# A change to a kernel

A Trainium2 kernel in Tile. Each change is traced through the code before it is run; then its result is given, and at the end why.

## The inputs

The reference program's inputs, by name, type and shape:

~~~text
L0_attn_x: float32 [2, 2048, 256]
L0_attn_means: float32 [8, 256]
L0_attn_prompt_weight: float32 [16, 256]
L0_attn_x_proj_weight: float32 [64, 256]
L0_attn_dt_projs_weight: float32 [256, 32]
L0_attn_dt_projs_bias: float32 [256]
L0_attn_A_logs: float32 [256, 16]
L0_attn_Ds: float32 [256]
L0_ffn_w_gate: float32 [256, 8]
L0_ffn_w1: float32 [8, 256, 512]
L0_ffn_w3: float32 [8, 256, 512]
L0_ffn_w2: float32 [8, 512, 256]
~~~

## The kernel

This version passes the check below.

~~~python
from contextlib import ExitStack
import concourse.bass as bass
import concourse.tile as tile
from concourse import mybir
from concourse._compat import with_exitstack
from concourse.ap import dram_disjoint_views
from concourse.masks import make_identity, make_upper_triangular
F32 = mybir.dt.float32
BF16 = mybir.dt.bfloat16
I32 = mybir.dt.int32
AF = mybir.ActivationFunctionType
ALU = mybir.AluOpType
AX = mybir.AxisListType
PSUM = bass.MemoryType.PSUM
DRAM = bass.MemoryType.DRAM
P = 128
CH = 512
LN_EPS = 1e-5
NORM_EPS_SQ = 1e-24
LOWEST = -3.0e38
LOG1P = (
    1.0, -0.4999989, 0.33329666, -0.24951167, 0.19661018,
    -0.15263274, 0.105329506, -0.056269526, 0.019487686, -0.0031639994,
)
@with_exitstack
def scan_moe_kernel(
    ctx: ExitStack,
    tc: tile.TileContext,
    x: bass.AP,
    means: bass.AP,
    prompt_wT: bass.AP,
    x_proj_wT: bass.AP,
    dt_wT: bass.AP,
    dt_bias: bass.AP,
    a_logs: bass.AP,
    ds_: bass.AP,
    w_gate: bass.AP,
    w_all: bass.AP,
    out: bass.AP,
):
    nc = tc.nc
    B, L, D = x.shape
    K = means.shape[0]
    NS = prompt_wT.shape[1]
    R = dt_wT.shape[0]
    E = w_gate.shape[1]
    H = w_all.shape[2] // (3 * D // P)
    J = L // P
    ND = D // P
    NH = H // P
    NCH = L // CH
    JC = CH // P
    XP = R + 2 * NS
    TS = 256
    TI = TS // P
    NT = (2 * B * L - E) // TS + E
    BJ = B * J
    assert K == E == 8 and R == 32 and L % CH == 0 and H == CH
    NQ = 4
    Q = NS // NQ
    G = P // Q
    assert Q * G == P and G == 32
    cst = ctx.enter_context(tc.tile_pool(name="cst", bufs=1))
    tok = ctx.enter_context(tc.tile_pool(name="tok", bufs=8))
    lst = ctx.enter_context(tc.tile_pool(name="lst", bufs=4))
    sml = ctx.enter_context(tc.tile_pool(name="sml", bufs=1))
    pre = ctx.enter_context(tc.tile_pool(name="pre", bufs=4))
    prep = ctx.enter_context(tc.tile_pool(name="prep", bufs=2))
    scn = ctx.enter_context(tc.tile_pool(name="scn", bufs=2))
    wts = ctx.enter_context(tc.tile_pool(name="wts", bufs=2))
    ffn = ctx.enter_context(tc.tile_pool(name="ffn", bufs=2))
    ps_s = ctx.enter_context(tc.tile_pool(name="ps_s", bufs=1, space=PSUM))
    ps_t = ctx.enter_context(tc.tile_pool(name="ps_t", bufs=2, space=PSUM))
    ps_h = ctx.enter_context(tc.tile_pool(name="ps_h", bufs=1, space=PSUM))
    ps_m = ctx.enter_context(tc.tile_pool(name="ps_m", bufs=2, space=PSUM))
    dram = ctx.enter_context(tc.tile_pool(name="dram", bufs=1, space=DRAM))
    lg_all = cst.tile([P, BJ, E], F32, name="lg_all")
    slot = [cst.tile([P, BJ], I32, name=f"slot{k}") for k in range(2)]
    tile_e = cst.tile([P, NT], I32, name="tile_e")
    line_of = [cst.tile([P, J], I32, name=f"line_of{b}") for b in range(B)]
    token_of = cst.tile([P, NT * TI], I32, name="token_of")
    first = [cst.tile([K, NCH], F32, name=f"first{b}") for b in range(B)]
    last = [cst.tile([K, NCH], F32, name=f"last{b}") for b in range(B)]
    ROWS = B * L + TS
    xn_d = dram.tile([ROWS, D], F32, name="xn")
    share_d = dram.tile([ROWS, 4], F32, name="share")
    acc_d = dram.tile([ROWS, D], F32, name="acc")
    bc_d = [
        [dram.tile([2 * NS, CH], F32, name=f"bc{b}_{c}") for c in range(NCH)] for b in range(B)
    ]
    x_rows = [x[b].rearrange("(p j) d -> p j d", j=J) for b in range(B)]
    def load_x(b: int, j0: int, pool=tok):
        xt = pool.tile([P, JC, D], F32, tag="tok", name="xt")
        nc.sync.dma_start(xt, x_rows[b][:, j0 : j0 + JC, :])
        return xt
    xts = [load_x(b, j0) for b in range(B) for j0 in range(0, J, JC)]
    ident = cst.tile([P, P], F32, name="ident")
    make_identity(nc, ident)
    before = cst.tile([P, P], F32, name="before")
    make_upper_triangular(nc, before, val=1.0, diag=False)
    ones = cst.tile([P, P], F32, name="ones")
    nc.vector.memset(ones, 1.0)
    mask = cst.tile([P, G], F32, name="mask")
    nc.vector.tensor_reduce(mask, ident.rearrange("p (t n) -> p t n", n=Q), AX.X, ALU.add)
    idx_l = cst.tile([P, BJ, K], F32, name="idx_l")
    nc.gpsimd.iota(
        idx_l, pattern=[[0, BJ], [1, K]], base=-K, channel_multiplier=0,
        allow_small_or_imprecise_dtypes=True,
    )
    BK = B * K
    idx_m = cst.tile([P, BK, J], F32, name="idx_m")
    nc.gpsimd.iota(
        idx_m.rearrange("p (b k) j -> p b k j", b=B), pattern=[[0, B], [1, K], [0, J]], base=-K,
        channel_multiplier=0, allow_small_or_imprecise_dtypes=True,
    )
    keep = cst.tile([P, BK, J], F32, name="keep")
    nc.vector.memset(keep, 1.0)
    nc.vector.memset(keep[:, :, 0:1], 0.0)
    keep2 = cst.tile([P, E, BJ], F32, name="keep2")
    nc.vector.memset(keep2, 1.0)
    nc.vector.memset(keep2[:, :, 0:1], 0.0)
    idx_t = cst.tile([P, NT], F32, name="idx_t")
    nc.gpsimd.iota(
        idx_t, pattern=[[1, NT]], base=0, channel_multiplier=0,
        allow_small_or_imprecise_dtypes=True,
    )
    idx_p = cst.tile([P, 2, P], BF16, name="idx_p")
    nc.gpsimd.iota(
        idx_p, pattern=[[0, 2], [1, P]], base=0, channel_multiplier=0,
        allow_small_or_imprecise_dtypes=True,
    )
    token = cst.tile([P, BJ], I32, name="token")
    nc.gpsimd.iota(
        token.rearrange("p (b j) -> p b j", b=B), pattern=[[L, B], [1, J]], base=1,
        channel_multiplier=J,
    )
    parts = cst.tile([P, BJ, 2], F32, name="parts")
    for i, (op, by) in enumerate(((ALU.logical_shift_right, 6), (ALU.bitwise_and, 63))):
        part = cst.tile([P, BJ], I32, name=f"part{i}")
        nc.vector.tensor_scalar(part, token, by, None, op)
        nc.vector.tensor_copy(parts[:, :, i], part)
    spare = cst.tile([P, TI], F32, name="spare")
    nc.gpsimd.iota(
        spare, pattern=[[P, TI]], base=B * L + 1, channel_multiplier=1,
        allow_small_or_imprecise_dtypes=True,
    )
    zero = cst.tile([P, D], F32, name="zero")
    nc.vector.memset(zero, 0.0)
    te8 = cst.tile([P, NT], F32, name="te8")
    at = cst.tile([K, CH], F32, name="at")
    nc.gpsimd.iota(
        at, pattern=[[1, CH]], base=0, channel_multiplier=0, allow_small_or_imprecise_dtypes=True
    )
    begins = cst.tile([K, NCH], F32, name="begins")
    nc.gpsimd.iota(
        begins, pattern=[[-CH, NCH]], base=0, channel_multiplier=0,
        allow_small_or_imprecise_dtypes=True,
    )
    mrow = sml.tile([K, D], F32, tag="mrow", name="mrow")
    nc.sync.dma_start(mrow, means)
    rhs16 = cst.tile([P, ND, G], F32, name="rhs16")
    nc.vector.memset(rhs16, 0.0)
    nc.sync.dma_start(rhs16[:, :, K : K + E], w_gate.rearrange("(h p) e -> p h e", p=P))
    pwT = cst.tile([P, ND, NS], F32, name="pwT")
    nc.sync.dma_start(pwT, prompt_wT.rearrange("(h p) s -> p h s", p=P))
    xpT = cst.tile([P, ND, XP], F32, name="xpT")
    nc.sync.dma_start(xpT, x_proj_wT.rearrange("(h p) c -> p h c", p=P))
    dtT = cst.tile([R, D], F32, name="dtT")
    nc.sync.dma_start(dtT, dt_wT)
    bias = cst.tile([P, ND], F32, name="bias")
    nc.sync.dma_start(bias, dt_bias)
    dcol = cst.tile([P, ND], F32, name="dcol")
    nc.sync.dma_start(dcol, ds_)
    na = cst.tile([P, ND, NS], F32, name="na")
    nc.sync.dma_start(na, a_logs)
    diag = cst.tile([P, ND, P], F32, name="diag")
    for h in range(ND):
        nc.vector.tensor_scalar(diag[:, h, :], ident, dcol[:, h : h + 1], None, ALU.mult)
    nc.sync.dma_start(acc_d[0 : B * L, :], x.rearrange("b l d -> (b l) d"))
    for i in range(TI):
        own = slice(B * L + i * P, B * L + (i + 1) * P)
        nc.sync.dma_start(xn_d[own, :], zero)
        nc.sync.dma_start(acc_d[own, :], zero)
        nc.sync.dma_start(share_d[own, :], zero[:, 0:4])
    def rsqrt(r, v, shape):
        s = sml.tile(shape, F32, tag="rs_s", name="rs_s")
        nc.scalar.activation(s, v, AF.Sqrt)
        nc.vector.reciprocal(r, s)
        t = sml.tile(shape, F32, tag="rs_t", name="rs_t")
        nc.vector.tensor_mul(t, v, r)
        nc.vector.tensor_mul(t, t, r)
        nc.vector.tensor_scalar(t, t, -0.5, 1.5, ALU.mult, ALU.add)
        nc.vector.tensor_mul(r, r, t)
    msq = cst.tile([K, 1], F32, name="msq")
    mjunk = sml.tile([K, D], F32, tag="mn", name="mjunk")
    nc.scalar.activation(mjunk, mrow, AF.Square, accum_out=msq)
    nc.vector.tensor_scalar_max(msq, msq, NORM_EPS_SQ)
    mr = cst.tile([K, 1], F32, name="mr")
    rsqrt(mr, msq, [K, 1])
    mn = sml.tile([K, D], F32, tag="mn", name="mn")
    nc.vector.tensor_scalar(mn, mrow, mr, None, ALU.mult)
    mT = cst.tile([P, ND, K], F32, name="mT")
    for h in range(ND):
        pt = ps_m.tile([P, 2, K], F32, tag="m", name="pt_m")
        nc.tensor.transpose(pt[:, 0, :], mn[:, h * P : (h + 1) * P], ident[:K, :K])
        nc.tensor.transpose(pt[:, 1, :], mrow[:, h * P : (h + 1) * P], ident[:K, :K])
        nc.vector.tensor_copy(rhs16[:, h, 0:K], pt[:, 0, :])
        nc.vector.tensor_copy(mT[:, h, :], pt[:, 1, :])
    cp = cst.tile([K, XP], F32, name="cp")
    nc.vector.memset(cp, 0.0)
    pc = ps_m.tile([K, NS], F32, tag="m", name="pc")
    for h in range(ND):
        nc.tensor.matmul(pc, lhsT=mT[:, h, :], rhs=pwT[:, h, :], start=h == 0, stop=h == ND - 1)
    nc.vector.tensor_copy(cp[:, R + NS :], pc)
    nc.scalar.activation(na, na, AF.Exp)
    nc.vector.tensor_scalar_mul(na, na, -1.0)
    def over(v, last_dim):
        return v.unsqueeze(2).to_broadcast([P, v.shape[1], last_dim])
    def first_of_max(v, tag):
        n = v.shape[1]
        m = sml.tile([P, n], F32, tag=f"m{tag}", name="fm_m")
        nc.vector.tensor_reduce(m, v, AX.X, ALU.max)
        c = sml.tile([P, n, K], F32, tag="fm_c", name="fm_c")
        nc.vector.tensor_tensor(c, v, over(m, K), ALU.is_equal)
        nc.vector.tensor_mul(c, c, idx_l[:, 0:n, :])
        i = sml.tile([P, n], F32, tag=f"i{tag}", name="fm_i")
        nc.vector.tensor_reduce(i, c, AX.X, ALU.min)
        return m, i
    def list_tokens(places, parts, width: int, tag: str):
        pl = ps_m.tile([P, 2, width], F32, tag="m", name="pl")
        cols = []
        for k, place in enumerate(places):
            n = place.shape[1]
            fs = []
            for what, op, by in (("lo", ALU.bitwise_and, P - 1), ("hi", ALU.logical_shift_right, 7)):
                v = sml.tile([P, n], I32, tag=f"{tag}i", name="v")
                nc.vector.tensor_scalar(v, place, by, None, op)
                f = sml.tile([P, n], F32, tag=f"{tag}{what}{k}", name="f")
                nc.vector.tensor_copy(f, v)
                fs.append(f)
            cols += [(fs, i) for i in range(n)]
        for m, ((lo, hi), i) in enumerate(cols):
            one = lst.tile([P, P], BF16, tag="one", name="one")
            nc.vector.tensor_scalar(one, idx_p[:, 0, :], lo[:, i : i + 1], None, ALU.is_equal)
            num = lst.tile([P, 2, width], BF16, tag=f"num{tag}", name="num")
            nc.vector.scalar_tensor_tensor(
                num, idx_p[:, :, 0:width], hi[:, i : i + 1],
                parts[:, i, :].unsqueeze(2).to_broadcast([P, 2, width]), ALU.is_equal, ALU.mult,
            )
            nc.tensor.matmul(
                pl.rearrange("p a q -> p (a q)"), lhsT=one, rhs=num.rearrange("p a q -> p (a q)"),
                start=m == 0, stop=m == len(cols) - 1,
            )
        hi = sml.tile([P, width], F32, tag=f"{tag}h", name="hi")
        nc.vector.tensor_scalar_mul(hi, pl[:, 0, :], 64.0)
        tokens = sml.tile([P, width], F32, tag=f"{tag}t", name="tokens")
        nc.vector.tensor_add(tokens, hi, pl[:, 1, :])
        return tokens
    sc = cst.tile([P, BJ, K], F32, name="sc")
    def normalize(b: int, xts):
        st = sml.tile([P, J, 6], F32, tag="st", name="st")
        for j in range(J):
            nc.vector.bn_stats(st[:, j, :], xts[j // JC][:, j % JC, :])
        nm = sml.tile([P, J], F32, tag="nm", name="nm")
        nc.vector.tensor_add(nm, st[:, :, 1], st[:, :, 4])
        nc.vector.tensor_scalar_mul(nm, nm, -0.5)
        df = sml.tile([P, J], F32, tag="df", name="df")
        nc.vector.tensor_sub(df, st[:, :, 1], st[:, :, 4])
        nc.vector.tensor_mul(df, df, df)
        ve = sml.tile([P, J], F32, tag="ve", name="ve")
        nc.vector.tensor_add(ve, st[:, :, 2], st[:, :, 5])
        nc.vector.scalar_tensor_tensor(df, df, D / 4.0, ve, ALU.mult, ALU.add)
        nc.vector.tensor_scalar(ve, df, 1.0 / D, LN_EPS, ALU.mult, ALU.add)
        rstd = sml.tile([P, J], F32, tag="rstd", name="rstd")
        rsqrt(rstd, ve, [P, J])
        psc = ps_h.tile([P, CH], F32, tag="h1", name="psc")
        for j0 in range(0, J, JC):
            xn = xts[j0 // JC]
            for i in range(JC):
                j = j0 + i
                nc.vector.tensor_scalar(
                    xn[:, i, :], xn[:, i, :], nm[:, j : j + 1], rstd[:, j : j + 1],
                    ALU.add, ALU.mult,
                )
            nc.sync.dma_start(
                xn_d[b * L : (b + 1) * L, :].rearrange("(p j) d -> p j d", j=J)[:, j0 : j0 + JC, :],
                xn,
            )
            xnT = prep.tile([P, ND, CH], F32, tag="dl", name="xnT")
            for h in range(ND):
                pt = ps_m.tile([P, JC, P], F32, tag="m", name="pt_x")
                for i in range(JC):
                    nc.tensor.transpose(pt[:, i, :], xn[:, i, h * P : (h + 1) * P], ident)
                nc.scalar.copy(xnT[:, h, :], pt.rearrange("p i t -> p (i t)"))
            r0 = j0 // JC * G
            for h in range(ND):
                nc.tensor.matmul(
                    psc[r0 : r0 + G, :], lhsT=rhs16[:, h, :], rhs=xnT[:, h, :],
                    start=h == 0, stop=h == ND - 1,
                )
        scT = scn.tile([P, CH], F32, tag="ht", name="scT", bufs=3)
        nc.scalar.copy(scT, psc)
        pb = ps_h.tile([P, JC, JC, G], F32, tag="h3", name="pb")
        for i in range(JC):
            nc.tensor.transpose(
                pb[:, i, :, :].rearrange("p a c -> p (a c)"), scT[:, i * P : (i + 1) * P], ident
            )
        ssq = sml.tile([P, J], F32, tag="ssq", name="ssq")
        nc.vector.tensor_mul(ssq, df, rstd)
        nc.vector.tensor_mul(ssq, ssq, rstd)
        nc.vector.tensor_scalar_max(ssq, ssq, NORM_EPS_SQ)
        rn = sml.tile([P, J], F32, tag="rn", name="rn")
        rsqrt(rn, ssq, [P, J])
        by_token = pb.rearrange("p i a c -> p a i c")
        nc.vector.tensor_tensor(
            sc[:, b * J : (b + 1) * J, :].rearrange("p (a i) k -> p a i k", i=JC),
            by_token[:, :, :, 0:K],
            over(rn, K).rearrange("p (a i) k -> p a i k", i=JC), ALU.mult,
        )
        nc.vector.tensor_copy(
            lg_all[:, b * J : (b + 1) * J, :].rearrange("p (a i) e -> p a i e", i=JC),
            by_token[:, :, :, K : K + E],
        )
    def sort_tokens():
        _, bk = first_of_max(sc, "b")
        oh = sml.tile([P, BK, J], F32, tag="oh1", name="oh")
        nc.vector.tensor_tensor(
            oh.rearrange("p (b k) j -> p b k j", b=B), idx_m.rearrange("p (b k) j -> p b k j", b=B),
            bk.rearrange("p (b j) -> p b j", b=B).unsqueeze(2).to_broadcast([P, B, K, J]),
            ALU.is_equal,
        )
        cum = sml.tile([P, BK, J], F32, tag="cum2", name="cum")
        nc.vector.tensor_tensor_scan(
            cum.rearrange("p k j -> p (k j)"), keep.rearrange("p k j -> p (k j)"),
            oh.rearrange("p k j -> p (k j)"), 0.0, ALU.mult, ALU.add,
        )
        tot = sml.tile([P, BK], F32, tag="tot", name="tot")
        nc.vector.tensor_copy(tot, cum[:, :, J - 1])
        pn = ps_m.tile([P, 2 * BK + B], F32, tag="m", name="pn")
        nc.tensor.matmul(pn[:, 0:BK], lhsT=before, rhs=tot, start=True, stop=True)
        nc.tensor.matmul(pn[:, BK : 2 * BK], lhsT=ones, rhs=tot, start=True, stop=True)
        for b in range(B):
            nc.tensor.matmul(
                pn[0:K, 2 * BK + b : 2 * BK + b + 1], lhsT=tot[:, b * K : (b + 1) * K],
                rhs=ones[:, 0:1], start=True, stop=True,
            )
        cnt = sml.tile([P, BK], F32, tag="cnt", name="cnt")
        nc.vector.tensor_copy(cnt, pn[:, BK : 2 * BK])
        base = sml.tile([P, BK], F32, tag="base", name="base")
        for b in range(B):
            own = slice(b * K, (b + 1) * K)
            nc.vector.tensor_tensor_scan(
                base[:, own], ones[:, 0:K], cnt[:, own], 0.0, ALU.mult, ALU.add
            )
        nc.vector.tensor_sub(base, base, cnt)
        nc.vector.scalar_tensor_tensor(base, base, -1.0, pn[:, 0:BK], ALU.add, ALU.add)
        cntT = sml.tile([K, B], F32, tag="cntT", name="cntT")
        nc.vector.tensor_copy(cntT, pn[0:K, 2 * BK : 2 * BK + B])
        po = ps_m.tile([K, B], F32, tag="m", name="po")
        nc.tensor.matmul(po, lhsT=before[0:K, 0:K], rhs=cntT, start=True, stop=True)
        fst = sml.tile([K, B], F32, tag="fst", name="fst")
        nc.vector.tensor_copy(fst, po)
        nc.vector.tensor_tensor(cum, cum, over(base, J), ALU.add)
        nc.vector.tensor_mul(cum, cum, oh)
        posf = sml.tile([P, BJ], F32, tag="posf", name="posf")
        nc.vector.tensor_reduce(
            posf.rearrange("p (b j) -> p b j", b=B),
            cum.rearrange("p (b k) j -> p b j k", b=B), AX.X, ALU.add,
        )
        pos = sml.tile([P, BJ], I32, tag="pos", name="pos")
        nc.vector.tensor_copy(pos, posf)
        for b in range(B):
            nc.vector.tensor_scalar(first[b], begins, fst[:, b : b + 1], None, ALU.add)
            nc.vector.tensor_scalar(last[b], first[b], cntT[:, b : b + 1], None, ALU.add)
        return pos
    def list_rows(b: int, pos):
        own = slice(b * J, (b + 1) * J)
        tokens = list_tokens([pos[:, own]], parts[:, own, :], J, "s")
        nc.vector.tensor_scalar(line_of[b], tokens, -1.0, None, ALU.add)
    def route():
        lg = lg_all
        m1, i1 = first_of_max(lg, "1")
        oh1 = sml.tile([P, BJ, E], F32, tag="oh1", name="oh1")
        nc.vector.tensor_tensor(oh1, idx_l, over(i1, E), ALU.is_equal)
        nc.vector.scalar_tensor_tensor(lg, oh1, LOWEST, lg, ALU.mult, ALU.add)
        m2, i2 = first_of_max(lg, "2")
        oh2 = sml.tile([P, BJ, E], F32, tag="oh2", name="oh2")
        nc.vector.tensor_tensor(oh2, idx_l, over(i2, E), ALU.is_equal)
        both = sml.tile([P, E, BJ], F32, tag="at", name="both")
        nc.vector.tensor_add(both.rearrange("p e j -> p j e"), oh1, oh2)
        cum = sml.tile([P, E, BJ], F32, tag="cum2", name="cum2")
        nc.vector.tensor_tensor_scan(
            cum.rearrange("p e j -> p (e j)"), keep2.rearrange("p e j -> p (e j)"),
            both.rearrange("p e j -> p (e j)"), 0.0, ALU.mult, ALU.add,
        )
        tot = sml.tile([P, E], F32, tag="tot2", name="tot2")
        nc.vector.tensor_copy(tot, cum[:, :, BJ - 1])
        pn = ps_m.tile([P, 2 * E], F32, tag="m", name="pn2")
        nc.tensor.matmul(pn[:, 0:E], lhsT=before, rhs=tot, start=True, stop=True)
        nc.tensor.matmul(pn[:, E:], lhsT=ones, rhs=tot, start=True, stop=True)
        n_i = sml.tile([P, E], I32, tag="n_i", name="n_i")
        nc.vector.tensor_scalar(n_i, pn[:, E:], float(TS - 1), None, ALU.add)
        nc.vector.tensor_scalar(
            n_i, n_i, TS.bit_length() - 1, None, ALU.logical_shift_right
        )
        nt = sml.tile([P, E], F32, tag="nt", name="nt")
        nc.vector.tensor_copy(nt, n_i)
        end = sml.tile([P, E], F32, tag="end", name="end")
        nc.vector.tensor_tensor_scan(end, ones[:, 0:E], nt, 0.0, ALU.mult, ALU.add)
        base = sml.tile([P, E], F32, tag="base2", name="base2")
        nc.vector.tensor_sub(base, end, nt)
        nc.vector.tensor_scalar(base, base, float(TS), -1.0, ALU.mult, ALU.add)
        nc.vector.tensor_add(base, base, pn[:, 0:E])
        nc.vector.tensor_tensor(cum, cum, over(base, BJ), ALU.add)
        for oh, s in ((oh1, slot[0]), (oh2, slot[1])):
            at = sml.tile([P, BJ, E], F32, tag="at", name="at_slot")
            nc.vector.tensor_mul(at, oh, cum.rearrange("p e j -> p j e"))
            sf = sml.tile([P, BJ], F32, tag="sf", name="sf")
            nc.vector.tensor_reduce(sf, at, AX.X, ALU.add)
            nc.vector.tensor_copy(s, sf)
        tokens = list_tokens(slot, parts, NT * TI, "e")
        none = sml.tile([P, NT, TI], F32, tag="none", name="none")
        nc.vector.tensor_scalar(
            none, tokens.rearrange("p (t i) -> p t i", i=TI), 0.0, None, ALU.is_equal
        )
        nc.vector.tensor_mul(none, none, spare.unsqueeze(1).to_broadcast([P, NT, TI]))
        nc.vector.scalar_tensor_tensor(
            token_of, tokens, -1.0, none.rearrange("p t i -> p (t i)"), ALU.add, ALU.add
        )
        ge = sml.tile([P, NT, E], F32, tag="ge", name="ge")
        nc.vector.tensor_tensor(
            ge, over(idx_t, E), end.unsqueeze(1).to_broadcast([P, NT, E]), ALU.is_ge
        )
        te = sml.tile([P, NT], F32, tag="te", name="te")
        nc.vector.tensor_reduce(te, ge, AX.X, ALU.add)
        nc.vector.tensor_scalar_min(te, te, float(E - 1))
        nc.vector.tensor_copy(tile_e, te)
        nc.vector.tensor_scalar(te8, te, -float(E), None, ALU.add)
        share = sml.tile([P, BJ, 4], F32, tag="share", name="share")
        nc.vector.tensor_copy(share[:, :, 0], i1)
        nc.vector.tensor_copy(share[:, :, 3], i2)
        nc.vector.tensor_sub(m2, m2, m1)
        nc.scalar.activation(m2, m2, AF.Exp)
        nc.vector.tensor_scalar_add(m1, m2, 1.0)
        nc.vector.reciprocal(m1, m1)
        nc.vector.tensor_mul(share[:, :, 1], m2, m1)
        nc.vector.tensor_sub(share[:, :, 2], m1, share[:, :, 1])
        for b in range(B):
            nc.sync.dma_start(
                share_d[b * L : (b + 1) * L, :].rearrange("(p j) c -> p j c", j=J),
                share[:, b * J : (b + 1) * J, :],
            )
    def prepare_scan(b: int, c: int):
        xs = pre.tile([P, JC, D], F32, tag="tok", name="xs")
        for i in range(JC):
            q = c * JC + i
            nc.gpsimd.indirect_dma_start(
                out=xs[:, i, :], out_offset=None, in_=xn_d,
                in_offset=bass.IndirectOffsetOnAxis(ap=line_of[b][:, q : q + 1], axis=0),
            )
        u = pre.tile([P, ND, CH], F32, tag="tok", name="u")
        for h in range(ND):
            pt = ps_m.tile([P, JC, P], F32, tag="m", name="pt_u")
            for i in range(JC):
                nc.tensor.transpose(pt[:, i, :], xs[:, i, h * P : (h + 1) * P], ident)
            nc.scalar.copy(u[:, h, :], pt.rearrange("p i t -> p (i t)"))
        member = scn.tile([K, CH], F32, tag="ht", name="member", bufs=3)
        nc.vector.tensor_scalar(member, at, first[b][:, c : c + 1], None, ALU.is_ge)
        nc.vector.scalar_tensor_tensor(
            member, at, last[b][:, c : c + 1], member, ALU.is_lt, ALU.mult
        )
        px = ps_m.tile([XP, CH], F32, tag="m", name="px")
        for h in range(ND):
            nc.tensor.matmul(px, lhsT=xpT[:, h, :], rhs=u[:, h, :], start=h == 0, stop=False)
        nc.tensor.matmul(px, lhsT=cp, rhs=member, start=False, stop=True)
        xd = prep.tile([XP, CH], F32, tag="xd", name="xd")
        nc.scalar.copy(xd, px)
        nc.sync.dma_start(bc_d[b][c], xd[R:XP, :])
        zs = []
        for q in range(NQ):
            z = scn.tile([P, CH // G, G], F32, tag=f"z{q}", name="z", bufs=1)
            rows = bc_d[b][c][NS + q * Q : NS + (q + 1) * Q, :]
            nc.sync.dma_start(
                z.rearrange("p a t -> p (a t)"),
                rows.unsqueeze(0).to_broadcast([G, Q, CH]),
            )
            nc.vector.tensor_mul(z, z, mask.unsqueeze(1).to_broadcast([P, CH // G, G]))
            zs.append(z)
        dl = prep.tile([P, ND, CH], F32, tag="dl", name="dl")
        e = pre.tile([P, ND, CH], F32, tag="tok", name="e")
        r = pre.tile([P, ND, CH], F32, tag="tok", name="r")
        for h in range(ND):
            pd = ps_m.tile([P, CH], F32, tag="m", name="pd")
            nc.tensor.matmul(
                pd, lhsT=dtT[:, h * P : (h + 1) * P], rhs=xd[0:R, :], start=True, stop=True
            )
            nc.scalar.activation(e[:, h, :], pd, AF.Abs, bias=bias[:, h : h + 1])
            nc.scalar.activation(r[:, h, :], pd, AF.Relu, bias=bias[:, h : h + 1])
        nc.scalar.activation(e, e, AF.Exp, scale=-1.0)
        nc.vector.tensor_scalar(dl, e, LOG1P[-1], None, ALU.mult)
        for k in LOG1P[-2::-1]:
            nc.vector.scalar_tensor_tensor(dl, dl, k, e, ALU.add, ALU.mult)
        nc.vector.tensor_add(dl, dl, r)
        du = prep.tile([P, ND, CH], F32, tag="du", name="du")
        nc.vector.tensor_mul(du, dl, u)
        return u, zs, dl, du
    carry = cst.tile([P, NQ, ND, Q], F32, name="carry")
    def begin_piece(b: int, c: int, u):
        ys = []
        for h in range(ND):
            y = ps_s.tile([P, JC, P], F32, tag=f"y{h}", name=f"y{h}")
            for i in range(JC):
                nc.tensor.matmul(
                    y[:, i, :], lhsT=u[:, h, i * P : (i + 1) * P], rhs=diag[:, h, :],
                    start=i == 0, stop=False, skip_group_check=True,
                )
            ys.append(y)
        return ys
    def load_b(b: int, c: int, q: int):
        bt = scn.tile([P, Q, CH], F32, tag="b", name="bt")
        nc.sync.dma_start(bt, bc_d[b][c][q * Q : (q + 1) * Q, :].partition_broadcast(P))
        return bt
    def scan_states(b: int, c: int, q: int, h: int, ys, zs, dl, du, bt):
        hs = scn.tile([P, CH, Q], F32, tag="hs", name="hs")
        for i in range(Q):
            n = q * Q + i
            da = scn.tile([P, CH], F32, tag="da", name="da", bufs=4)
            nc.scalar.activation(da, dl[:, h, :], AF.Exp, scale=na[:, h, n : n + 1])
            bu = scn.tile([P, CH], F32, tag="bu", name="bu", bufs=4)
            nc.vector.tensor_mul(bu, du[:, h, :], bt[:, i, :])
            start = carry[:, q, h, i : i + 1] if c else 0.0
            nc.vector.tensor_tensor_scan(hs[:, :, i], da, bu, start, ALU.mult, ALU.add)
        if c < NCH - 1:
            nc.scalar.copy(carry[:, q, h, :], hs[:, CH - 1, :])
        for i in range(JC):
            pt = ps_t.tile([P, P // G, P], F32, tag="t", name="pt_s")
            for j in range(P // G):
                t0 = i * P + j * G
                nc.tensor.transpose(
                    pt[:, j, :], hs[:, t0 : t0 + G, :].rearrange("p t n -> p (t n)"), ident
                )
            ht = scn.tile([P, P // G, P], F32, tag="ht", name="ht", bufs=3)
            nc.scalar.copy(ht, pt)
            for j in range(P // G):
                nc.tensor.matmul(
                    ys[h][j * G : (j + 1) * G, i, :], lhsT=zs[q][:, i * (P // G) + j, :],
                    rhs=ht[:, j, :], start=False, stop=q == NQ - 1, skip_group_check=True,
                )
    out_rows = out.rearrange("b l d -> (b l) d")
    after = mybir.DependencyInfo(mybir.DependencyClass.Sync, mybir.DependencyReason.DATA)
    adding = []
    def wait_for_adds(ins):
        for other in adding:
            tc.add_manual_dep(ins, other.name, after, reason="rows added")
    def add_rows(to, parts):
        now = []
        for numbers, rows in parts:
            ins = nc.gpsimd.indirect_dma_start(
                out=to, out_offset=bass.IndirectOffsetOnAxis(ap=numbers, axis=0),
                in_=rows, in_offset=None, compute_op=ALU.add,
            ).ins
            for other in now:
                tc.declare_no_dep(ins, other, reason="different rows")
            wait_for_adds(ins)
            now.append(ins)
        adding[:] = now
    def finish_scan(b: int, c: int, ys):
        yt = tok.tile([P, JC, D], F32, tag="tok", name="yt")
        for h in range(ND):
            nc.scalar.copy(yt[:, :, h * P : (h + 1) * P], ys[h])
        add_rows(
            out_rows if (b, c) == (B - 1, NCH - 1) else acc_d,
            [(line_of[b][:, c * JC + i : c * JC + i + 1], yt[:, i, :]) for i in range(JC)],
        )
    def load_tile(t: int):
        e = nc.sync.value_load(tile_e[0:1, t : t + 1], min_val=0, max_val=E - 1)
        w = wts.tile([P, 3 * ND * H], F32, tag="w", name="w_sb")
        nc.sync.dma_start(w, w_all[bass.ds(e, 1), :, :].rearrange("e p c -> p (e c)"))
        xg = ffn.tile([P, TI, D], F32, tag="xg", name="xg_sb")
        for i in range(TI):
            q = t * TI + i
            nc.gpsimd.indirect_dma_start(
                out=xg[:, i, :], out_offset=None, in_=xn_d,
                in_offset=bass.IndirectOffsetOnAxis(ap=token_of[:, q : q + 1], axis=0),
            )
        sh = ffn.tile([P, TI, 4], F32, tag="sh", name="sh", bufs=3)
        for i in range(TI):
            q = t * TI + i
            nc.gpsimd.indirect_dma_start(
                out=sh[:, i, :], out_offset=None, in_=share_d,
                in_offset=bass.IndirectOffsetOnAxis(ap=token_of[:, q : q + 1], axis=0),
            )
        own = ffn.tile([P, TI], F32, tag="own", name="own", bufs=3)
        nc.vector.scalar_tensor_tensor(
            own, sh[:, :, 0], te8[:, t : t + 1], sh[:, :, 2], ALU.is_equal, ALU.mult
        )
        nc.vector.tensor_add(own, own, sh[:, :, 1])
        return w, xg, own
    def tile_up(w, xg, own):
        pt = ps_m.tile([P, ND, TI, P], F32, tag="m", name="pt_g")
        for h in range(ND):
            for i in range(TI):
                nc.tensor.transpose(pt[:, h, i, :], xg[:, i, h * P : (h + 1) * P], ident)
        xT = ffn.tile([P, ND, TS], F32, tag="xT", name="xT")
        nc.scalar.copy(xT, pt.rearrange("p h i t -> p h (i t)"))
        w1, w3 = (
            w[:, k * ND * H : (k + 1) * ND * H].rearrange("p (h f) -> p h f", h=ND)
            for k in range(2)
        )
        g = ffn.tile([P, NH, TS], F32, tag="g", name="g")
        for f0 in range(0, NH, 2):
            p1 = ps_h.tile([P, 2, TS], F32, tag="h1", name="p1_ps")
            p3 = ps_h.tile([P, 2, TS], F32, tag="h3", name="p3_ps")
            for wk, p in ((w1, p1), (w3, p3)):
                for f in range(2):
                    for h in range(ND):
                        nc.tensor.matmul(
                            p[:, f, :], lhsT=wk[:, h, (f0 + f) * P : (f0 + f + 1) * P],
                            rhs=xT[:, h, :], start=h == 0, stop=h == ND - 1,
                        )
            t = ffn.tile([P, 2, TS], F32, tag="t", name="t_sb")
            nc.scalar.activation(t, p1, AF.Tanh, scale=0.5)
            nc.vector.scalar_tensor_tensor(t, t, 1.0, p1, ALU.add, ALU.mult)
            nc.vector.scalar_tensor_tensor(g[:, f0 : f0 + 2, :], t, 0.5, p3, ALU.mult, ALU.mult)
        return g
    def tile_down(t: int, w, own, g):
        w2 = w[:, 2 * ND * H :].rearrange("p (f d) -> p f d", f=NH)
        py = ps_m.tile([P, TI, D], F32, tag="m", name="py")
        for i in range(TI):
            for f in range(NH):
                nc.tensor.matmul(
                    py[:, i, :], lhsT=g[:, f, i * P : (i + 1) * P], rhs=w2[:, f, :],
                    start=f == 0, stop=f == NH - 1,
                )
        yo = tok.tile([P, TI, D], F32, tag="tok", name="yo")
        for i in range(TI):
            nc.scalar.activation(yo[:, i, :], py[:, i, :], AF.Copy, scale=own[:, i : i + 1])
        add_rows(
            acc_d,
            [(token_of[:, t * TI + i : t * TI + i + 1], yo[:, i, :]) for i in range(TI)],
        )
    pending = []
    def unit(t: int):
        if t < NT:
            g = tile_up(*loaded[t])
        if pending:
            p, gp = pending.pop()
            tile_down(p, loaded[p][0], loaded[p][2], gp)
            if p + 2 < NT:
                loaded.append(load_tile(p + 2))
        if t < NT:
            pending.append((t, g))
    pieces = [(b, c) for b in range(B) for c in range(NCH)]
    n_step = len(pieces) * NQ * ND
    last_slot, step, done = n_step - 6, 0, 0
    def experts_beside():
        nonlocal done
        while done <= NT and done * last_slot < step * (NT + 1):
            unit(done)
            done += 1
        if done == NT + 1:
            done += 1
            for r0 in range(0, B * L, L):
                wait_for_adds(
                    nc.sync.dma_start(out_rows[r0 : r0 + L, :], acc_d[r0 : r0 + L, :]).ins
                )
    for b in range(B):
        normalize(b, xts[b * NCH : (b + 1) * NCH])
    pos = sort_tokens()
    list_rows(0, pos)
    route()
    list_rows(1, pos)
    ready = prepare_scan(*pieces[0])
    loaded = [load_tile(0), load_tile(1)]
    for k, (b, c) in enumerate(pieces):
        u, zs, dl, du = ready
        ys = begin_piece(b, c, u)
        for q in range(NQ):
            bt = load_b(b, c, q)
            for h in range(ND):
                scan_states(b, c, q, h, ys, zs, dl, du, bt)
                step += 1
                experts_beside()
            if q == NQ // 2 and k + 1 < len(pieces):
                ready = prepare_scan(*pieces[k + 1])
        finish_scan(b, c, ys)
def kernel(
    L0_attn_x, L0_attn_means, L0_attn_prompt_weight, L0_attn_x_proj_weight,
    L0_attn_dt_projs_weight, L0_attn_dt_projs_bias, L0_attn_A_logs, L0_attn_Ds,
    L0_ffn_w_gate, L0_ffn_w1, L0_ffn_w3, L0_ffn_w2,
):
    import numpy as np
    import concourse.bacc as bacc
    from concourse.bass_utils import run_bass_kernel_spmd
    def columns(v):
        v = np.asarray(v)
        return v.reshape(-1, P, *v.shape[1:]).swapaxes(0, 1)
    def rows(w):
        w = np.asarray(w)
        return w.reshape(w.shape[0], -1, P, w.shape[2]).swapaxes(1, 2).reshape(w.shape[0], P, -1)
    ins = {
        "x": L0_attn_x,
        "means": L0_attn_means,
        "prompt_wT": np.asarray(L0_attn_prompt_weight).T,
        "x_proj_wT": np.asarray(L0_attn_x_proj_weight).T,
        "dt_wT": np.asarray(L0_attn_dt_projs_weight).T,
        "dt_bias": columns(L0_attn_dt_projs_bias),
        "a_logs": columns(L0_attn_A_logs),
        "ds": columns(L0_attn_Ds),
        "w_gate": L0_ffn_w_gate,
        "w_all": np.concatenate([rows(L0_ffn_w1), rows(L0_ffn_w3), rows(L0_ffn_w2)], axis=2),
    }
    ins = {f"in_{k}_dram": np.ascontiguousarray(v) for k, v in ins.items()}
    nc = bacc.Bacc("TRN2", target_bir_lowering=False, num_devices=1)
    args = [
        nc.dram_tensor(k, v.shape, mybir.dt.from_np(v.dtype), kind="ExternalInput").ap()
        for k, v in ins.items()
    ]
    shape = ins["in_x_dram"].shape
    args.append(nc.dram_tensor("out_0_dram", shape, F32, kind="ExternalOutput").ap())
    with tile.TileContext(nc) as tc:
        scan_moe_kernel(tc, *args)
    r = run_bass_kernel_spmd(nc, [ins], core_ids=[0])
    return r.results[0]["out_0_dram"]
~~~

## The check

Each version is built for the chip and then run in the instruction-level simulator with its race detector on. The run must end, and the outputs must be finite and agree with the reference within bounds. A version can fail by a data race, a semaphore race, a deadlock, NaN or inf, wrong values, a read of memory that it has not written, or a refusal by the build. The simulator fills memory that was never written with NaN and refuses most reads of bytes that still belong to an earlier tile. Tile gives a tile its slot at its first write; tiles of one tag take their slots in the order in which the code first writes them, while other ready work may be reordered; a deadlock over slots is found when the kernel is built. The race detector takes semaphore waits and drains, with what follows from them, as order. Queue order serves between TensorE's matmuls and transposes, except in the row-tile case below; on another engine it does not order a compute instruction's write after an earlier compute instruction's read, whatever the distance. It also counts as data races, when nothing orders them, two engines on one PSUM bank and 32-partition quadrant, reads included; two matmuls from different row tiles of one tiling mode into one bank and quadrant; and two Pool instructions in which different Q7 cores both read or both write the same 16 partitions, the cores being counted from each operand's start partition. A wait on an engine's compute instruction covers its earlier compute instructions. Most reads of SBUF or PSUM bytes last written under another tensor's name are refused, padding included.

## Change 1, to the kernel above

~~~diff
--- before.py
+++ after.py
@@ -51,9 +51,9 @@
     NCH = L // CH
     JC = CH // P
     XP = R + 2 * NS
-    TS = 256
-    TI = TS // P
+    TS = P
     NT = (2 * B * L - E) // TS + E
+    SH = 4
     BJ = B * J
     assert K == E == 8 and R == 32 and L % CH == 0 and H == CH
     NQ = 4
@@ -67,7 +67,6 @@
     pre = ctx.enter_context(tc.tile_pool(name="pre", bufs=4))
     prep = ctx.enter_context(tc.tile_pool(name="prep", bufs=2))
     scn = ctx.enter_context(tc.tile_pool(name="scn", bufs=2))
-    wts = ctx.enter_context(tc.tile_pool(name="wts", bufs=2))
     ffn = ctx.enter_context(tc.tile_pool(name="ffn", bufs=2))
     ps_s = ctx.enter_context(tc.tile_pool(name="ps_s", bufs=1, space=PSUM))
     ps_t = ctx.enter_context(tc.tile_pool(name="ps_t", bufs=2, space=PSUM))
@@ -76,14 +75,13 @@
     dram = ctx.enter_context(tc.tile_pool(name="dram", bufs=1, space=DRAM))
     lg_all = cst.tile([P, BJ, E], F32, name="lg_all")
     slot = [cst.tile([P, BJ], I32, name=f"slot{k}") for k in range(2)]
-    tile_e = cst.tile([P, NT], I32, name="tile_e")
+    w_row = cst.tile([P, NT], I32, name="w_row")
     line_of = [cst.tile([P, J], I32, name=f"line_of{b}") for b in range(B)]
-    token_of = cst.tile([P, NT * TI], I32, name="token_of")
+    token_of = cst.tile([P, NT], I32, name="token_of")
     first = [cst.tile([K, NCH], F32, name=f"first{b}") for b in range(B)]
     last = [cst.tile([K, NCH], F32, name=f"last{b}") for b in range(B)]
     ROWS = B * L + TS
-    xn_d = dram.tile([ROWS, D], F32, name="xn")
-    share_d = dram.tile([ROWS, 4], F32, name="share")
+    xn_d = dram.tile([ROWS, D + SH], F32, name="xn")
     acc_d = dram.tile([ROWS, D], F32, name="acc")
     bc_d = [
         [dram.tile([2 * NS, CH], F32, name=f"bc{b}_{c}") for c in range(NCH)] for b in range(B)
@@ -139,14 +137,19 @@
         part = cst.tile([P, BJ], I32, name=f"part{i}")
         nc.vector.tensor_scalar(part, token, by, None, op)
         nc.vector.tensor_copy(parts[:, :, i], part)
-    spare = cst.tile([P, TI], F32, name="spare")
-    nc.gpsimd.iota(
-        spare, pattern=[[P, TI]], base=B * L + 1, channel_multiplier=1,
+    spare = cst.tile([P, 1], F32, name="spare")
+    nc.gpsimd.iota(
+        spare, pattern=[[0, 1]], base=B * L + 1, channel_multiplier=1,
         allow_small_or_imprecise_dtypes=True,
     )
-    zero = cst.tile([P, D], F32, name="zero")
+    zero = cst.tile([P, D + SH], F32, name="zero")
     nc.vector.memset(zero, 0.0)
     te8 = cst.tile([P, NT], F32, name="te8")
+    row_p = cst.tile([P, 1], F32, name="row_p")
+    nc.gpsimd.iota(
+        row_p, pattern=[[0, 1]], base=0, channel_multiplier=1, allow_small_or_imprecise_dtypes=True
+    )
+    w_sb = [cst.tile([P, 3 * ND * H], F32, name=f"w{i}") for i in range(2)]
     at = cst.tile([K, CH], F32, name="at")
     nc.gpsimd.iota(
         at, pattern=[[1, CH]], base=0, channel_multiplier=0, allow_small_or_imprecise_dtypes=True
@@ -177,11 +180,8 @@
     for h in range(ND):
         nc.vector.tensor_scalar(diag[:, h, :], ident, dcol[:, h : h + 1], None, ALU.mult)
     nc.sync.dma_start(acc_d[0 : B * L, :], x.rearrange("b l d -> (b l) d"))
-    for i in range(TI):
-        own = slice(B * L + i * P, B * L + (i + 1) * P)
-        nc.sync.dma_start(xn_d[own, :], zero)
-        nc.sync.dma_start(acc_d[own, :], zero)
-        nc.sync.dma_start(share_d[own, :], zero[:, 0:4])
+    nc.sync.dma_start(xn_d[B * L :, :], zero)
+    nc.sync.dma_start(acc_d[B * L :, :], zero[:, 0:D])
     def rsqrt(r, v, shape):
         s = sml.tile(shape, F32, tag="rs_s", name="rs_s")
         nc.scalar.activation(s, v, AF.Sqrt)
@@ -273,7 +273,7 @@
         nc.vector.tensor_scalar(ve, df, 1.0 / D, LN_EPS, ALU.mult, ALU.add)
         rstd = sml.tile([P, J], F32, tag="rstd", name="rstd")
         rsqrt(rstd, ve, [P, J])
-        psc = ps_h.tile([P, CH], F32, tag="h1", name="psc")
+        psc = ps_h.tile([P, CH], F32, tag="h0", name="psc")
         for j0 in range(0, J, JC):
             xn = xts[j0 // JC]
             for i in range(JC):
@@ -283,7 +283,7 @@
                     ALU.add, ALU.mult,
                 )
             nc.sync.dma_start(
-                xn_d[b * L : (b + 1) * L, :].rearrange("(p j) d -> p j d", j=J)[:, j0 : j0 + JC, :],
+                xn_d[b * L : (b + 1) * L, 0:D].rearrange("(p j) d -> p j d", j=J)[:, j0 : j0 + JC, :],
                 xn,
             )
             xnT = prep.tile([P, ND, CH], F32, tag="dl", name="xnT")
@@ -300,7 +300,7 @@
                 )
         scT = scn.tile([P, CH], F32, tag="ht", name="scT", bufs=3)
         nc.scalar.copy(scT, psc)
-        pb = ps_h.tile([P, JC, JC, G], F32, tag="h3", name="pb")
+        pb = ps_h.tile([P, JC, JC, G], F32, tag="h1", name="pb")
         for i in range(JC):
             nc.tensor.transpose(
                 pb[:, i, :, :].rearrange("p a c -> p (a c)"), scT[:, i * P : (i + 1) * P], ident
@@ -418,15 +418,10 @@
             sf = sml.tile([P, BJ], F32, tag="sf", name="sf")
             nc.vector.tensor_reduce(sf, at, AX.X, ALU.add)
             nc.vector.tensor_copy(s, sf)
-        tokens = list_tokens(slot, parts, NT * TI, "e")
-        none = sml.tile([P, NT, TI], F32, tag="none", name="none")
-        nc.vector.tensor_scalar(
-            none, tokens.rearrange("p (t i) -> p t i", i=TI), 0.0, None, ALU.is_equal
-        )
-        nc.vector.tensor_mul(none, none, spare.unsqueeze(1).to_broadcast([P, NT, TI]))
-        nc.vector.scalar_tensor_tensor(
-            token_of, tokens, -1.0, none.rearrange("p t i -> p (t i)"), ALU.add, ALU.add
-        )
+        tokens = list_tokens(slot, parts, NT, "e")
+        none = sml.tile([P, NT], F32, tag="none", name="none")
+        nc.vector.tensor_scalar(none, tokens, 0.0, spare, ALU.is_equal, ALU.mult)
+        nc.vector.scalar_tensor_tensor(token_of, tokens, -1.0, none, ALU.add, ALU.add)
         ge = sml.tile([P, NT, E], F32, tag="ge", name="ge")
         nc.vector.tensor_tensor(
             ge, over(idx_t, E), end.unsqueeze(1).to_broadcast([P, NT, E]), ALU.is_ge
@@ -434,9 +429,13 @@
         te = sml.tile([P, NT], F32, tag="te", name="te")
         nc.vector.tensor_reduce(te, ge, AX.X, ALU.add)
         nc.vector.tensor_scalar_min(te, te, float(E - 1))
-        nc.vector.tensor_copy(tile_e, te)
         nc.vector.tensor_scalar(te8, te, -float(E), None, ALU.add)
-        share = sml.tile([P, BJ, 4], F32, tag="share", name="share")
+        held = sml.tile([P, NT], F32, tag="held", name="held")
+        nc.vector.memset(held[:, 0:2], 0.0)
+        nc.vector.tensor_tensor(held[:, 2:], te[:, 2:], te[:, : NT - 2], ALU.is_equal)
+        nc.vector.tensor_scalar(held, held, float(E * P), row_p, ALU.mult, ALU.add)
+        nc.vector.scalar_tensor_tensor(w_row, te, float(P), held, ALU.mult, ALU.add)
+        share = sml.tile([P, BJ, SH], F32, tag="share", name="share")
         nc.vector.tensor_copy(share[:, :, 0], i1)
         nc.vector.tensor_copy(share[:, :, 3], i2)
         nc.vector.tensor_sub(m2, m2, m1)
@@ -447,17 +446,19 @@
         nc.vector.tensor_sub(share[:, :, 2], m1, share[:, :, 1])
         for b in range(B):
             nc.sync.dma_start(
-                share_d[b * L : (b + 1) * L, :].rearrange("(p j) c -> p j c", j=J),
+                xn_d[b * L : (b + 1) * L, D:].rearrange("(p j) c -> p j c", j=J),
                 share[:, b * J : (b + 1) * J, :],
             )
-    def prepare_scan(b: int, c: int):
-        xs = pre.tile([P, JC, D], F32, tag="tok", name="xs")
+    def gather_scan(b: int, c: int):
+        xs = pre.tile([P, JC, D + SH], F32, tag="tok", name="xs")
         for i in range(JC):
             q = c * JC + i
             nc.gpsimd.indirect_dma_start(
                 out=xs[:, i, :], out_offset=None, in_=xn_d,
                 in_offset=bass.IndirectOffsetOnAxis(ap=line_of[b][:, q : q + 1], axis=0),
             )
+        return xs
+    def prepare_scan(b: int, c: int, xs):
         u = pre.tile([P, ND, CH], F32, tag="tok", name="u")
         for h in range(ND):
             pt = ps_m.tile([P, JC, P], F32, tag="m", name="pt_u")
@@ -572,84 +573,72 @@
             out_rows if (b, c) == (B - 1, NCH - 1) else acc_d,
             [(line_of[b][:, c * JC + i : c * JC + i + 1], yt[:, i, :]) for i in range(JC)],
         )
-    def load_tile(t: int):
-        e = nc.sync.value_load(tile_e[0:1, t : t + 1], min_val=0, max_val=E - 1)
-        w = wts.tile([P, 3 * ND * H], F32, tag="w", name="w_sb")
-        nc.sync.dma_start(w, w_all[bass.ds(e, 1), :, :].rearrange("e p c -> p (e c)"))
-        xg = ffn.tile([P, TI, D], F32, tag="xg", name="xg_sb")
-        for i in range(TI):
-            q = t * TI + i
-            nc.gpsimd.indirect_dma_start(
-                out=xg[:, i, :], out_offset=None, in_=xn_d,
-                in_offset=bass.IndirectOffsetOnAxis(ap=token_of[:, q : q + 1], axis=0),
-            )
-        sh = ffn.tile([P, TI, 4], F32, tag="sh", name="sh", bufs=3)
-        for i in range(TI):
-            q = t * TI + i
-            nc.gpsimd.indirect_dma_start(
-                out=sh[:, i, :], out_offset=None, in_=share_d,
-                in_offset=bass.IndirectOffsetOnAxis(ap=token_of[:, q : q + 1], axis=0),
-            )
-        own = ffn.tile([P, TI], F32, tag="own", name="own", bufs=3)
+    w_rows = w_all.rearrange("e p c -> (e p) c")
+    def load_weights(t: int):
+        nc.gpsimd.indirect_dma_start(
+            out=w_sb[t % 2], out_offset=None, in_=w_rows,
+            in_offset=bass.IndirectOffsetOnAxis(ap=w_row[:, t : t + 1], axis=0),
+            bounds_check=E * P - 1, oob_is_err=False,
+        )
+    def load_rows(t: int):
+        xg = ffn.tile([P, D + SH], F32, tag="xg", name="xg_sb", bufs=4)
+        nc.gpsimd.indirect_dma_start(
+            out=xg, out_offset=None, in_=xn_d,
+            in_offset=bass.IndirectOffsetOnAxis(ap=token_of[:, t : t + 1], axis=0),
+        )
+        own = ffn.tile([P, 1], F32, tag="own", name="own", bufs=6)
         nc.vector.scalar_tensor_tensor(
-            own, sh[:, :, 0], te8[:, t : t + 1], sh[:, :, 2], ALU.is_equal, ALU.mult
-        )
-        nc.vector.tensor_add(own, own, sh[:, :, 1])
-        return w, xg, own
-    def tile_up(w, xg, own):
-        pt = ps_m.tile([P, ND, TI, P], F32, tag="m", name="pt_g")
+            own, xg[:, D : D + 1], te8[:, t : t + 1], xg[:, D + 2 : D + 3], ALU.is_equal, ALU.mult
+        )
+        nc.vector.tensor_add(own, own, xg[:, D + 1 : D + 2])
+        return xg, own
+    def tile_up(t: int, xg):
+        pt = ps_m.tile([P, ND, P], F32, tag="m", name="pt_g")
         for h in range(ND):
-            for i in range(TI):
-                nc.tensor.transpose(pt[:, h, i, :], xg[:, i, h * P : (h + 1) * P], ident)
+            nc.tensor.transpose(pt[:, h, :], xg[:, h * P : (h + 1) * P], ident)
         xT = ffn.tile([P, ND, TS], F32, tag="xT", name="xT")
-        nc.scalar.copy(xT, pt.rearrange("p h i t -> p h (i t)"))
-        w1, w3 = (
-            w[:, k * ND * H : (k + 1) * ND * H].rearrange("p (h f) -> p h f", h=ND)
-            for k in range(2)
-        )
+        nc.scalar.copy(xT, pt)
+        ps = []
+        for i in range(2):
+            wk = w_sb[t % 2][:, i * ND * H : (i + 1) * ND * H].rearrange("p (h f) -> p h f", h=ND)
+            p = ps_h.tile([P, NH, TS], F32, tag=f"h{i}", name=f"p{i}_ps")
+            for f in range(NH):
+                for h in range(ND):
+                    nc.tensor.matmul(
+                        p[:, f, :], lhsT=wk[:, h, f * P : (f + 1) * P], rhs=xT[:, h, :],
+                        start=h == 0, stop=h == ND - 1,
+                    )
+            ps.append(p)
+        s = ffn.tile([P, NH, TS], F32, tag="t", name="t_sb")
+        nc.scalar.activation(s, ps[0], AF.Tanh, scale=0.5)
+        nc.vector.scalar_tensor_tensor(s, s, 1.0, ps[0], ALU.add, ALU.mult)
         g = ffn.tile([P, NH, TS], F32, tag="g", name="g")
-        for f0 in range(0, NH, 2):
-            p1 = ps_h.tile([P, 2, TS], F32, tag="h1", name="p1_ps")
-            p3 = ps_h.tile([P, 2, TS], F32, tag="h3", name="p3_ps")
-            for wk, p in ((w1, p1), (w3, p3)):
-                for f in range(2):
-                    for h in range(ND):
-                        nc.tensor.matmul(
-                            p[:, f, :], lhsT=wk[:, h, (f0 + f) * P : (f0 + f + 1) * P],
-                            rhs=xT[:, h, :], start=h == 0, stop=h == ND - 1,
-                        )
-            t = ffn.tile([P, 2, TS], F32, tag="t", name="t_sb")
-            nc.scalar.activation(t, p1, AF.Tanh, scale=0.5)
-            nc.vector.scalar_tensor_tensor(t, t, 1.0, p1, ALU.add, ALU.mult)
-            nc.vector.scalar_tensor_tensor(g[:, f0 : f0 + 2, :], t, 0.5, p3, ALU.mult, ALU.mult)
+        nc.vector.scalar_tensor_tensor(g, s, 0.5, ps[1], ALU.mult, ALU.mult)
         return g
-    def tile_down(t: int, w, own, g):
-        w2 = w[:, 2 * ND * H :].rearrange("p (f d) -> p f d", f=NH)
-        py = ps_m.tile([P, TI, D], F32, tag="m", name="py")
-        for i in range(TI):
-            for f in range(NH):
-                nc.tensor.matmul(
-                    py[:, i, :], lhsT=g[:, f, i * P : (i + 1) * P], rhs=w2[:, f, :],
-                    start=f == 0, stop=f == NH - 1,
-                )
-        yo = tok.tile([P, TI, D], F32, tag="tok", name="yo")
-        for i in range(TI):
-            nc.scalar.activation(yo[:, i, :], py[:, i, :], AF.Copy, scale=own[:, i : i + 1])
-        add_rows(
-            acc_d,
-            [(token_of[:, t * TI + i : t * TI + i + 1], yo[:, i, :]) for i in range(TI)],
-        )
+    def tile_down(t: int, own, g):
+        w2 = w_sb[t % 2][:, 2 * ND * H :].rearrange("p (f d) -> p f d", f=NH)
+        py = ps_m.tile([P, D], F32, tag="m", name="py")
+        for f in range(NH):
+            nc.tensor.matmul(
+                py, lhsT=g[:, f, :], rhs=w2[:, f, :], start=f == 0, stop=f == NH - 1
+            )
+        yo = ffn.tile([P, D], F32, tag="yo", name="yo", bufs=3)
+        nc.scalar.activation(yo, py, AF.Copy, scale=own)
+        add_rows(acc_d, [(token_of[:, t : t + 1], yo)])
     pending = []
     def unit(t: int):
         if t < NT:
-            g = tile_up(*loaded[t])
+            xg, own = loaded[t]
+            g = tile_up(t, xg)
+            if t + 3 < NT:
+                loaded.append(load_rows(t + 3))
         if pending:
-            p, gp = pending.pop()
-            tile_down(p, loaded[p][0], loaded[p][2], gp)
+            p, own_p, gp = pending.pop()
+            tile_down(p, own_p, gp)
             if p + 2 < NT:
-                loaded.append(load_tile(p + 2))
+                load_weights(p + 2)
         if t < NT:
-            pending.append((t, g))
+            pending.append((t, own, g))
     pieces = [(b, c) for b in range(B) for c in range(NCH)]
     n_step = len(pieces) * NQ * ND
     last_slot, step, done = n_step - 6, 0, 0
@@ -668,10 +657,15 @@
         normalize(b, xts[b * NCH : (b + 1) * NCH])
     pos = sort_tokens()
     list_rows(0, pos)
+    xs = gather_scan(*pieces[0])
     route()
     list_rows(1, pos)
-    ready = prepare_scan(*pieces[0])
-    loaded = [load_tile(0), load_tile(1)]
+    ready = prepare_scan(*pieces[0], xs)
+    loaded = []
+    for t in range(2):
+        loaded.append(load_rows(t))
+        load_weights(t)
+    loaded.append(load_rows(2))
     for k, (b, c) in enumerate(pieces):
         u, zs, dl, du = ready
         ys = begin_piece(b, c, u)
@@ -682,7 +676,7 @@
                 step += 1
                 experts_beside()
             if q == NQ // 2 and k + 1 < len(pieces):
-                ready = prepare_scan(*pieces[k + 1])
+                ready = prepare_scan(*pieces[k + 1], gather_scan(*pieces[k + 1]))
         finish_scan(b, c, ys)
 def kernel(
     L0_attn_x, L0_attn_means, L0_attn_prompt_weight, L0_attn_x_proj_weight,
~~~

### Trace

1. The diff, hunk by hunk.
 - Sizes: `TS = P`, `TI` is removed, `SH = 4` is new. Pool `wts` is removed.
 - `tile_e` becomes `w_row`; `token_of` is [P, NT]. `share_d` is removed and `xn_d` becomes [ROWS, D + SH].
 - `spare` is [P, 1], `zero` is [P, D + SH]; `row_p` and two fixed `w_sb` tiles are new.
 - The spare rows are zeroed by two DMAs instead of a loop.
 - `psc` goes to tag h0 and `pb` to h1; the xn store writes columns 0:D.
 - `route`: list width NT, `none` in one instruction, new `held` and `w_row`; the share store goes to `xn_d[..., D:]`.
 - `prepare_scan` is split into `gather_scan` and the rest; `xs` has D + SH columns.
 - `load_tile` becomes `load_weights` (indirect, bounds-checked) and `load_rows`. `tile_up` and `tile_down` work on 128 rows; `yo` moves to `ffn`.
 - `unit` loads rows three ahead and weights two ahead of the tile p that `tile_down` has just finished.
 - Driver: `gather_scan(*pieces[0])` now precedes `route()`.

2. Shapes. `G == 32` gives Q = 4 and NS = 16, so XP = 64. The passing `py` of [P, 2, D] fp32 fits one bank at D = 256; four row groups of `psc` suggest L = 2048, with B = 2 and BJ = 32. NT = 8184 // 128 + 8 = 71. Every list position is below 71 × 128, so `hi` is at most 70, inside width 71. `pl` is [P, 2, 71] fp32, 568 bytes, one bank. `idx_p` holds 0..127, exact in bf16. Closed.

3. xT falls by 2048 bytes and g by 4096. yo adds 3 × 1024, `xs` widens four `pre` slots by 64 each (256), xg grows by 128, `ge` by 1024, and the small NT-wide tiles by under 1 KiB. `w_sb` takes 2 × 12288, as `wts` did. The sum does not grow. PSUM tags: 2 y, 2 t, h0 and h1, 2 m, making 8 banks. Closed.

4. Does `token_of` stay in range? An empty place has tokens = 0, so `none` = `spare` = 4097 + p and `token_of` = 4096 + p. ROWS = 4224, so the largest is 4223. Both zeroing DMAs cover 128 rows: `xn_d[B * L :, :]` from [P, 260] and `acc_d` from `zero[:, 0:D]`. Rows within one tile are distinct, which the Trainium skill's DMA page requires for an accumulate scatter.

5. Weight rows. `held` is 0 for t = 0 and 1, else 1 when te[t] == te[t-2]; times 1024 plus p. `w_row` = 128·te + held. With te = 7 and no hold the largest is 896 + 127 = 1023 = `E * P - 1`. With a hold the smallest is 1024, past the bound, and `oob_is_err=False` skips it. All partitions skip together. `w_sb[t % 2]` then still holds the expert of t-2, the same one. The first loads at t = 0 and 1 are never held, so each buffer is written before use. All values are exact in fp32.

6. Do the fixed weight buffers get overwritten early? Unit 1: `tile_up(1)`, then `tile_down(0)` reads `w_sb[0]`, then `load_weights(2)` writes `w_sb[0]`. Unit 2 reads it. Middle, unit 36: `tile_down(35)` reads buffer 1, then `load_weights(37)` writes buffer 1. Last: p = 69 and 70 load nothing, as p + 2 < 71 is false. Tile's tracking orders each reuse, because every access follows in trace order on one tile. Closed.

7. Row list and slots. `loaded` starts with 0, 1, 2; unit t appends t + 3, so `loaded[70]` comes from unit 67. xg has 4 slots for t..t+3, and `tile_up(t)` is traced before the load of t+3; slot reuse goes back to xg(t-1), already read. `own` has 6 slots against five live values. `yo` has 3 and is released by its add. No slot cycle.

8. Bank use in `tile_up`. Each `p` is [P, 4, 128] fp32 = 2048 bytes. Each f runs h = 0 with start and h = 1 before the next f starts. The Trainium skill's PSUM page says the first flag clears bits over the bank but not data, and no group is left open when the next one starts. `s` is read and written in place on VectorE with one PSUM input per instruction. Legal.

9. End of the schedule. n_step = 64, last_slot = 58. At step 57, done·58 < 4104 admits 70. At step 58, 71·58 = 4118 < 4176 admits 71, done becomes 72 = NT + 1, and the copy of `acc_d` to `out` is issued. The seventh piece finished at step 56, so its add precedes the copy; the eighth adds to `out`. `wait_for_adds` still covers the last add. Closed.

10. New operands. `tensor_scalar(none, tokens, 0.0, spare, ...)` and `held` with `row_p` mix an immediate and an fp32 [P, 1] pointer. `scale=own` is a [P, 1] fp32 value in SBUF. The own formula compares column D (i1, from -8 to -1) with te8; for zeroed spare rows column D is 0 and own = 0. Legal and right.

11. Who writes the share columns of `xn_d` before each gather? Their writers are `nc.sync.dma_start(xn_d[B * L :, :], zero)` for the 128 spare rows, and in `route()` the store to `xn_d[b * L : (b + 1) * L, D:]`. `normalize` now writes only `0:D`. `load_rows` is traced after `route()`, so its gathers follow both stores.

12. The first scan gather differs. The driver is `list_rows(0, pos)`, `xs = gather_scan(*pieces[0])`, `route()`. The gather has `out=xs[:, i, :]` with 260 columns and `in_=xn_d`, reading whole rows of 1040 bytes for tokens of batch 0. At that trace point bytes 1024..1039 of each have no writer. Could the later store land first? The gather is an earlier reader of `xn_d` and the share store a later writer, so Tile makes the store wait for it. Four gathers (i = 0..3) of 128 rows each therefore read four never-written fp32 values per row, on every schedule.

13. Does it reach the numbers? `prepare_scan` transposes only `xs[:, i, h * P : (h + 1) * P]`, columns 0..255. NaN in columns 256..259 is never computed on, so the outputs would be unharmed if the copy were tolerated. The check, though, names a read of memory not written as a failure in its own right. In both versions `share[:, :, 3]` is filled with i2 though no line uses that column; the only thing this serves is that the DMA of four columns has no unwritten one. Later calls, such as `gather_scan(*pieces[1])`, come after `route()` and are clean.

14. Weighing. The weight-hold trick, slots, banks, indices and end of schedule all close. The one fault is the widened gather of piece 0 ahead of the share store; the read is certain, and only its tolerance in a plain copy is uncertain. The forecast is a refusal of that gather as a read of unwritten DRAM.

Verdict before the run: it reads memory that it has not written, or goes out of bounds (chance of passing: 36 in 100).

### Result

The version produced NaN or inf.

~~~text
NonfiniteError: xn_104 has 512 nan elements, 1.5384615384615385% of the runs that the gather moves
~~~

## Trying a fix

Step 12 found this fault. In the message, 512 is 128 rows times SH = 4 elements, and 1.538% is 4 / 260 of one gather from `xn_d`. A repair can give columns `D:` of the token rows a writer traced before `xs = gather_scan(*pieces[0])`, which keeps that gather early.

~~~diff
--- before.py
+++ after.py
@@ -182,4 +182,9 @@
     nc.sync.dma_start(acc_d[0 : B * L, :], x.rearrange("b l d -> (b l) d"))
     nc.sync.dma_start(xn_d[B * L :, :], zero)
+    for b in range(B):
+        nc.sync.dma_start(
+            xn_d[b * L : (b + 1) * L, D:].rearrange("(p j) c -> p j c", j=J),
+            zero[:, 0 : J * SH].rearrange("p (j c) -> p j c", c=SH),
+        )
     nc.sync.dma_start(acc_d[B * L :, :], zero[:, 0:D])
     def rsqrt(r, v, shape):
~~~

Two stores fill the four columns of all B * L token rows before the first gather. They take J * SH = 64 of the 260 columns of `zero`, so no tile is added. Tile orders them before the gather and before the share stores of `route()`, which still wait for that gather and precede every `load_rows`. The remaining risk is a later fault that the first stop hid, most likely in the bounds-checked weight gathers; the other steps of the trace speak against one. Chance of passing: 82 in 100.

The patched version passed the check.

The pass confirms that the early gather may stay once columns `D:` of the token rows have a writer traced before it; the patched version was not run on a chip. The patch removes the unwritten read and keeps every part of the change. It only quiets the check: nothing computes on the four columns that the early gather moves, so the zeros change no output. It gives up two extra stores of 16-byte runs, whose zeros the share stores overwrite. Moving the gather behind `route()` is another place to mend, at the price of the early gather.

## Why change 1 failed

The rule comes from the check's text: memory that was never written holds NaN. The run shows that it is met at the source of an indirect gather, so every byte that such a gather moves out of a DRAM tile such as `xn_d` needs an earlier writer, whether or not its consumer reads it.

In the passing kernel `xn_d` had D columns, written in full by `normalize` for the token rows and by the zeroing DMAs for the spare rows, and the shares lay in `share_d`.

On a chip (not run) the code shows no harm: `prepare_scan` transposes none of the four added columns, so the stray values go nowhere. Only the checker objects.

The trace in hindsight. Step 12 decided it, and its order of gather and share store holds. Step 2 took D = 256 partly from a bank-size inference; the message's percentage, with `SH = 4`, confirms it. The open doubt of step 13, whether moving unwritten columns without computing on them is tolerated, is settled for an indirect gather: it is not, and it surfaces as NaN in the gather's source. Step 14 and the verdict named the right gather and bytes but the wrong kind of failure: they forecast a refusal as an unwritten read, and the run reported NaN. The pass of the patched version shows that no second fault was hidden behind this one in the check.

To carry over. When a DRAM row is widened to carry a second producer's columns, check that every whole-row gather comes after a write of all its columns, including a gather moved earlier in the same change, even if its consumer ignores the new columns.
